# A change to a kernel

A Trainium2 kernel in raw Bass for eight cores. Each change is traced through the code before it is run; then its result is given, and at the end why.

## The inputs

The reference program's inputs, by name, type and shape, before any split over the cores:

~~~text
L0_attn_x: float32 [8, 2048, 1024]
L0_attn_wq: float32 [1024, 128]
L0_attn_wk: float32 [1024, 128]
L0_attn_wv: float32 [1024, 128]
L0_attn_wo: float32 [128, 1024]
L0_ffn_router_weight: float32 [32, 1024]
L0_ffn_router_bias: float32 [32]
L0_ffn_gate_w: float32 [32, 512, 1024]
L0_ffn_up_w: float32 [32, 512, 1024]
L0_ffn_down_w: float32 [32, 1024, 512]
L0_ffn_shared_gate_w: float32 [1024, 1024]
L0_ffn_shared_up_w: float32 [1024, 1024]
L0_ffn_shared_down_w: float32 [1024, 1024]
~~~

## The kernel

This version passes the check below. Parts that the changes do not touch are left out, as marked.

~~~python
import numpy as np
import concourse.bass as bass
import concourse.mybir as mybir
from concourse.bass_utils import run_bass_kernel_spmd
from concourse.bass import IndirectOffsetOnAxis
from contextlib import ExitStack
F32 = mybir.dt.float32
BF16 = mybir.dt.bfloat16
I32 = mybir.dt.int32
U32 = mybir.dt.uint32
AF = mybir.ActivationFunctionType
ALU = mybir.AluOpType
AX = mybir.AxisListType
SCALE_ATT = 1.0 / (128.0 ** 0.5)
NEG_BIG = -1.0e30
T = 2048
NR = 32
H, I, DH, SH_I = 1024, 512, 128, 1024
NE = NR + 2
TT = T // 128
NTW = 512
NNT = T // NTW
KC = H // 128
IC = I // 128
NSUB = NTW // 128
NSCHED = (4 * T) // 128 + 32
NL = 4
PL = NSCHED // NL
XB = 3
SEM_NAMES = (
    "s_x0", "s_x1", "s_x2", "s_x3", "s_bias", "s_w", "s_rw", "s_pool", "s_pe", "s_dve", "dv",
    "ln_mv", "ln_rs", "ln_sc", "ln_x", "ln_tr", "ln_cp", "ln_st0", "ln_st1",
    "rt_mm", "rt_sg", "rt_sel", "rt_rk", "rt_ab", "rt_r", "rt_row",
    "w_sh0", "w_sh1",
    "sh_g", "sh_u", "sh_act", "sh_mul", "sh_d", "sh_acc",
    "sp_x0", "sp_x1", "sp_x2", "sp_tr", "sp_xt",
    "sp_wg0", "sp_wg1", "sp_wg2", "sp_wg3",
    "sp_g", "sp_u", "sp_act", "sp_mul", "sp_th", "sp_ht", "sp_d", "sp_ev",
    "sp_st0", "sp_st1", "sp_st2", "sp_st3",
    "mg_ld0", "mg_ld1", "mg_acc",
    "at_pj", "at_pc", "at_sc", "at_nms", "at_ex", "at_rs", "at_tr", "at_tc",
    "at_cx", "at_cs", "at_ct", "at_cc", "at_o", "at_oc",
    "y_st",
)
class Tick:
    def __init__(self, sem):
        self.sem = sem
        self.n = 0
    def __call__(self, ins):
        ins.then_inc(self.sem, 1)
        self.n += 1
        return self.n
def build_program():
    nc = bass.Bass("TRN2", target_bir_lowering=False)
    x_in = nc.dram_tensor("x", [T, H], F32, kind="ExternalInput").ap()
    wq_in = nc.dram_tensor("wq", [H, DH], F32, kind="ExternalInput").ap()
    wk_in = nc.dram_tensor("wk", [H, DH], F32, kind="ExternalInput").ap()
    wv_in = nc.dram_tensor("wv", [H, DH], F32, kind="ExternalInput").ap()
    wo_in = nc.dram_tensor("wo", [DH, H], F32, kind="ExternalInput").ap()
    rw_in = nc.dram_tensor("rw", [128, KC * 32], F32, kind="ExternalInput").ap()
    rb_in = nc.dram_tensor("rb", [32], F32, kind="ExternalInput").ap()
    wall_in = nc.dram_tensor("wall", [NR * 128, 12288], F32, kind="ExternalInput").ap()
    wsh_in = nc.dram_tensor("wsh", [2, 128, 12288], F32, kind="ExternalInput").ap()
    y_out = nc.dram_tensor("y", [T, H], F32, kind="ExternalOutput").ap()
    xln_d = nc.dram_tensor("xln_d", [T, 1024], BF16, kind="Internal").ap()
    pout_d = nc.dram_tensor("pout_d", [4 * T, 1024], F32, kind="Internal").ap()
    ctx = ExitStack()
    S = {n: ctx.enter_context(nc.semaphore(n)) for n in SEM_NAMES}
    def sb(name, shape, dt):
        return ctx.enter_context(nc.sbuf_tensor(name, shape, dt))
    def psum(name, shape, dt):
        return ctx.enter_context(nc.psum_tensor(name, shape, dt))
    x_sb = sb("x_sb", [128, TT * 1024], F32)
    xfm = sb("xfm", [128, KC * T], BF16)
    xln = sb("xln", [128, 2 * 1024], BF16)
    wT_sb = [sb(f"wT{b}", [128, 12288], BF16) for b in range(3)]
    wL = [w[:, 0:12288] for w in wT_sb] + [xfm[:, 0:12288]]
    mgb = [wT_sb[b][:, 0:8192].bitcast(F32) for b in (0, 2)]
    xg2 = sb("xg2", [128, 1024], BF16)
    xgT = sb("xgT", [128, 2 * 1024], BF16)
    sG = sb("sG", [128, IC * NTW], BF16)
    hfm = sb("hfm", [128, IC * NTW], BF16)
    xg = [xln[:, 0:1024], xln[:, 1024:2048], xg2[:, :]]
    hb = [sG[:, 1024:1536], sG[:, 1536:2048]]
    hT = [hfm[:, 0:512], hfm[:, 512:1024]]
    qfm = wT_sb[1][:, 0 * T:1 * T]
    kfm = wT_sb[1][:, 1 * T:2 * T]
    vtm = wT_sb[1][:, 2 * T:3 * T]
    ctxfm = wT_sb[1][:, 3 * T:4 * T]
    wqb, wkb, wvb, wob = (wT_sb[1][:, 4 * T + 1024 * a:4 * T + 1024 * (a + 1)]
                          for a in range(4))
    arow2 = [xln[:, 0:T], sG[:, 0:T]]
    aT = hfm[:, 0:T]
    ctxscr = sb("ctxscr", [128, 128], BF16)
    rwT = sb("rwT", [128, KC * 32], BF16)
    bias_row = sb("bias_row", [1, 32], F32)
    bias_bc = sb("bias_bc", [128, 32], F32)
    ones1 = sb("ones1", [1, 128], F32)
    ident = sb("ident", [128, 128], BF16)
    maskc = sb("maskc", [128, 128], F32)
    bnscr = sb("bnscr", [128, 24], F32)
    mv = sb("mv", [128, 2 * TT], F32)
    rstd = sb("rstd", [128, TT], F32)
    nmrs = sb("nmrs", [128, TT], F32)
    lnt1 = sb("lnt1", [128, TT], F32)
    iota_m = sb("iota_m", [128, 128], BF16)
    iota_j = sb("iota_j", [128, NSCHED], BF16)
    tril4 = sb("tril4", [128, 16], F32)
    ones128 = sb("ones128", [128, 128], BF16)
    mx8 = sb("mx8", [128, 8 * TT], F32)
    ix8 = sb("ix8", [128, 8 * TT], U32)
    gsm = [sb(f"gsm{i}", [128, 64], F32) for i in range(4)]
    wsum = sb("wsum", [128, TT], F32)
    nti = sb("nti", [128, 32], I32)
    ntf = sb("ntf", [128, 32], F32)
    scan = [sb(f"scan{i}", [128, 48], F32) for i in range(2)]
    dhi = sb("dhi", [128, 4 * TT], BF16)
    dlo = sb("dlo", [128, 4 * TT], BF16)
    didx = sb("didx", [128, 4 * TT], I32)
    rsum = sb("rsum", [128, NSCHED], F32)
    rzero = sb("rzero", [128, NSCHED], F32)
    ATS = []
    for ci in range(2):
        ATS.append({nm: sb(f"at_{nm}{ci}", [128, wdt], F32) for nm, wdt in (
            ("part", 4), ("nm", 1), ("nms", 1), ("sum", 1), ("rinv", 1))})
    spool = sb("spool", [128, 2048], F32)
    xtail = xfm[:, 12288:16384].bitcast(F32)
    mixsc = [spool[:, 0:1024], spool[:, 1024:2048], xtail[:, 0:1024], xtail[:, 1024:2048]]
    triu128 = sb("triu128", [128, 128], BF16)
    selbf = sb("selbf", [128, 512], BF16)
    jcol = sb("jcol", [128, 1], F32)
    dst4i = sb("dst4i", [128, 4 * TT], I32)
    e4f = sb("e4f", [128, 4 * TT], F32)
    w4a = sb("w4a", [128, 4 * TT], F32)
    iota_e = sb("iota_e", [128, 32], F32)
    rowi = sb("rowi", [128, NSCHED], I32)
    srow = sb("srow", [128, NSCHED], I32)
    rq = sb("rq", [128, NSCHED], I32)
    rqf = sb("rqf", [128, NSCHED], F32)
    kval = sb("kval", [128, 4 * TT], BF16)
    idxwi = sb("idxwi", [128, NSCHED], I32)
    pGU = [psum(f"pgu{i}", [128, 512], F32) for i in range(4)]
    pD0 = psum("pd0", [128, 512], F32)
    pD1 = psum("pd1", [128, 512], F32)
    pT = psum("pt", [128, 1024], BF16)
    pXb = psum("px", [128, 1024], BF16)
    pX = pXb[:, :].bitcast(F32)
    pD = (pD0, pD1)
    pL = (pT, pXb)
    xfm3 = xfm[:, :].rearrange("p (c t) -> p c t", c=KC)
    mv2 = mv[:, :].rearrange("p (t two) -> p t two", two=2)
    wr = wT_sb[1][:, :].bitcast(F32)
    scores = wr[:, 0:512]
    sfc = wr[:, 512:1024]
    rt0 = wr[:, 1024:1536]
    rt1 = wr[:, 1536:2048]
    oh = wr[:, 2048:4096]
    prod = wr[:, 4096:6144]
    dstf = gsm[0]
    cmp_j = wr[:, 512:512 + 32 * NSCHED]
    schedf = wr[:, 3584:3584 + NSCHED]
    schede = wr[:, 3712:3712 + NSCHED]
    oha = [wT_sb[1][:, 8192 + 512 * i:8192 + 512 * (i + 1)] for i in range(2)]
    ohb = [wT_sb[1][:, 9216 + 768 * i:9216 + 768 * (i + 1)] for i in range(2)]
    pTf = pT[:, :].bitcast(F32)
    pCnt = pTf[:, 0:32]
    pR = pTf[:, 64:64 + 2 * NSCHED]
    def pe_setup(te):
        te.wait_ge(S["s_pool"], POOL_CONSTS)
        te.wait_ge(S["s_bias"], 16)
        te.matmul(pX[:, 0:32], ones1[0:1, :], bias_row[0:1, :],
                  start=True, stop=True).then_inc(S["s_pe"], 1)
        te.wait_ge(S["s_dve"], 1)
        te.wait_ge(S["s_rw"], 16)
    def pe_ln_tile(te, n, t):
        m = TT * n + t
        xl = xln[:, 1024 * (t % 2):1024 * (t % 2 + 1)]
        te.wait_ge(S["ln_x"], m + 1)
        if m >= 2:
            te.wait_ge(S["ln_cp"], m - 1)
        for kk in range(KC):
            i_ = te.transpose(pL[t % 2][:, 128 * kk:128 * (kk + 1)],
                              xl[:, 128 * kk:128 * (kk + 1)], ident[:, :])
        i_.then_inc(S["ln_tr"], 1)
    def pe_routing(te, inv):
        te.wait_ge(S["ln_cp"], TT * (2 * inv + 1))
        for t in range(TT):
            for kk in range(KC):
                i_ = te.matmul(pX[:, 32 * t:32 * (t + 1)],
                               xfm[:, T * kk + 128 * t:T * kk + 128 * (t + 1)],
                               rwT[:, 32 * kk:32 * (kk + 1)],
                               start=(kk == 0), stop=(kk == KC - 1))
        i_.then_inc(S["rt_mm"], 1)
    def pe_rank(te, inv):
        te.wait_ge(S["rt_sel"], inv + 1)
        te.wait_ge(S["rt_sg"], inv + 1)
        te.wait_ge(S["ln_cp"], TT * (2 * inv + 1))
        te.matmul(pX[:, 0:512], triu128[:, :], selbf[:, 0:512], start=True, stop=False)
        for t in range(TT - 1):
            n = TT - 1 - t
            te.matmul(pX[:, 32 * (t + 1):512].rearrange("p (n e) -> p n e", e=32), ones128[:, :],
                      selbf[:, 32 * t:32 * (t + 1)].unsqueeze(1).broadcast_to([128, n, 32]),
                      start=False, stop=(t == TT - 2))
        for t in range(TT):
            i_ = te.matmul(pCnt, ones128[:, :], selbf[:, 32 * t:32 * (t + 1)],
                           start=(t == 0), stop=(t == TT - 1))
        i_.then_inc(S["rt_rk"], 1)
    def pe_rows(te, inv, t):
        te.wait_ge(S["rt_ab"], TT * inv + t + 1)
        for k in range(4):
            i_ = te.matmul(pR, oha[t % 2][:, 128 * k:128 * (k + 1)],
                           ohb[t % 2][:, 192 * k:192 * (k + 1)],
                           start=(t == 0 and k == 0), stop=(t == TT - 1 and k == 3))
        i_.then_inc(S["rt_r"], 1)
# ... lines 215 to 249 left out
                        te.wait_ge(S["sh_acc"], 8 * blk_ + gi - 1)
                    for c in range(IC):
                        o = 8192 + 1024 * c + 512 * h2
                        i_ = te.matmul(
                            pb[:, 0:512],
                            hfm[:, NTW * c + 128 * s_:NTW * c + 128 * (s_ + 1)],
                            wT[:, o:o + 512], start=(c == 0), stop=(c == IC - 1))
                    i_.then_inc(S["sh_d"], 1)
                if a == 0 and nt == 0:
                    pe_rank(te, inv)
        te.wait_ge(S["sh_acc"], 64 * (inv + 1))
        te.wait_ge(S["rt_row"], inv + 1)
    def pe_sp_xtr(te, inv, k):
        J = NSCHED * inv + k
        te.wait_ge(S[f"sp_x{k % XB}"], 16 * ((NSCHED // XB) * inv + k // XB + 1))
        te.wait_ge(S["sp_xt"], J)
        for kk in range(KC):
            i_ = te.transpose(pT[:, 128 * kk:128 * (kk + 1)],
                              xg[k % XB][:, 128 * kk:128 * (kk + 1)], ident[:, :])
        i_.then_inc(S["sp_tr"], 1)
    def pe_sp_htr(te, inv, k):
        J = NSCHED * inv + k
        te.wait_ge(S["sp_mul"], J + 1)
        te.wait_ge(S["sp_ht"], J)
        for c in range(IC):
            i_ = te.transpose(pXb[:, 128 * c:128 * (c + 1)],
                              hb[k % 2][:, 128 * c:128 * (c + 1)], ident[:, :])
        i_.then_inc(S["sp_th"], 1)
    def pe_sp_down(te, inv, k):
        J = NSCHED * inv + k
        b = k % NL
        te.wait_ge(S["sp_ht"], J + 1)
        for h2 in range(2):
            if 2 * J + h2 >= 2:
                te.wait_ge(S["sp_ev"], 2 * J + h2 - 1)
            for c in range(IC):
                o = 8192 + 1024 * c + 512 * h2
                i_ = te.matmul(pD[h2][:, 0:512], hT[k % 2][:, 128 * c:128 * (c + 1)],
                               wL[b][:, o:o + 512], start=(c == 0), stop=(c == IC - 1))
            i_.then_inc(S["sp_d"], 1)
    def pe_sparse(te, inv):
        pe_sp_xtr(te, inv, 0)
        for k in range(NSCHED):
            J = NSCHED * inv + k
            b = k % NL
            n_ = 16 * (PL * inv + k // NL + 1)
            xT = xgT[:, 1024 * (k % 2):1024 * (k % 2 + 1)]
            te.wait_ge(S["sp_xt"], J + 1)
            te.wait_ge(S[f"sp_wg{b}"], n_)
            if k >= 2:
                te.wait_ge(S["sp_act"], J - 1)
            for kk in range(KC):
                i_ = te.matmul(pGU[k % 2][:, 0:512], xT[:, 128 * kk:128 * (kk + 1)],
                               wL[b][:, 512 * kk:512 * (kk + 1)],
                               start=(kk == 0), stop=(kk == KC - 1))
            i_.then_inc(S["sp_g"], 1)
            if k >= 1:
                pe_sp_htr(te, inv, k - 1)
            if k >= 2:
                te.wait_ge(S["sp_mul"], J - 1)
            for kk in range(KC):
                i_ = te.matmul(pGU[2 + k % 2][:, 0:512], xT[:, 128 * kk:128 * (kk + 1)],
                               wL[b][:, 4096 + 512 * kk:4096 + 512 * (kk + 1)],
                               start=(kk == 0), stop=(kk == KC - 1))
            i_.then_inc(S["sp_u"], 1)
            if k + 1 < NSCHED:
                pe_sp_xtr(te, inv, k + 1)
            if k >= 1:
                pe_sp_down(te, inv, k - 1)
        pe_sp_htr(te, inv, NSCHED - 1)
        pe_sp_down(te, inv, NSCHED - 1)
    def pe_attention(te):
        te.wait_ge(S["ln_cp"], 2 * TT)
        te.wait_ge(S["s_w"], 64)
        for w, wb_ in enumerate((wqb, wkb)):
            for nt in range(NNT):
                te.wait_ge(S["at_pc"], NNT * w + nt)
                for kk in range(KC):
                    i_ = te.matmul(pGU[w][:, 0:NTW], wb_[:, 128 * kk:128 * (kk + 1)],
                                   xfm[:, T * kk + NTW * nt:T * kk + NTW * (nt + 1)],
                                   start=(kk == 0), stop=(kk == KC - 1))
                i_.then_inc(S["at_pj"], 1)
        for tg in range(4):
            te.wait_ge(S["at_pc"], 8 + tg)
            for ts_ in range(4):
                tt_ = 4 * tg + ts_
                for kk in range(KC):
                    i_ = te.matmul(pGU[2][:, 128 * ts_:128 * (ts_ + 1)],
                                   xfm[:, T * kk + 128 * tt_:T * kk + 128 * (tt_ + 1)],
                                   wvb[:, 128 * kk:128 * (kk + 1)],
                                   start=(kk == 0), stop=(kk == KC - 1))
# ... lines 341 to 347 left out
    def pe_at_out(te, t):
        for h2 in range(2):
            m = 2 * t + h2
            if m >= 2:
                te.wait_ge(S["at_oc"], m - 1)
            te.matmul(pD[h2][:, 0:512], ctxfm[:, 128 * t:128 * (t + 1)],
                      wob[:, 512 * h2:512 * (h2 + 1)],
                      start=True, stop=True).then_inc(S["at_o"], 1)
    def pe_at_scores(te, qi):
        for j in range(qi + 1):
            bk = j // 4
            if j % 4 == 0 and qi >= 1:
                te.wait_ge(S["at_ex"], EXPS[qi - 1] + min(bk, NBK[qi - 1] - 1) + 1)
            i_ = te.matmul(pGU[bk][:, 128 * (j % 4):128 * (j % 4 + 1)],
                           qfm[:, 128 * qi:128 * (qi + 1)], kfm[:, 128 * j:128 * (j + 1)],
                           start=True, stop=True)
        i_.then_inc(S["at_sc"], 1)
# ... lines 365 to 388 left out
        for inv in range(2):
# ... lines 390 to 406 left out
    def dve_setup(v, dv):
        dv(v.memset(scan[0][:, :], 0.0))
        dv(v.memset(scan[1][:, :], 0.0))
        v.wait_ge(S["s_pe"], 1)
        v.tensor_copy(out=bias_bc[:, :], in_=pX[:, 0:32]).then_inc(S["s_dve"], 1)
        v.wait_ge(S["s_dve"], 1)
    def dve_ln(v, dv, n):
        aggr = [dv.n, dv.n]
        for t in range(TT + 1):
            if t < TT:
# ... lines 417 to 432 left out
                v.tensor_scalar(out=lnt1[:, t:t + 1], in0=mv2[:, t, 1:2], scalar1=1e-5,
                                scalar2=None, op0=ALU.add).then_inc(S["ln_mv"], 1)
            if t >= 1:
                u = t - 1
# ... lines 437 to 439 left out
                v.scalar_tensor_tensor(out=nmrs[:, u:u + 1], in0=mv2[:, u, 0:1], scalar=-1.0,
                                       in1=rstd[:, u:u + 1], op0=ALU.mult,
                                       op1=ALU.mult).then_inc(S["ln_sc"], 1)
    def dve_select(v, dv, inv):
        sfc3 = sfc.rearrange("p (g j) -> p g j", j=8)
# ... lines 445 to 449 left out
        k = dv(v.tensor_tensor(
            out=sfc_te, in0=scores.rearrange("p (t e) -> p t e", e=32),
            in1=bias_bc[:, :].unsqueeze(1).broadcast_to([128, TT, 32]), op=ALU.add))
        v.wait_ge(dv.sem, k)
        k = dv(v.tensor_reduce(out=m1, in_=sfc3, axis=AX.X, op=ALU.max))
# ... lines 455 to 458 left out
        v.wait_ge(dv.sem, k)
        dv(v.tensor_reduce(out=cnt, in_=rt0_3, axis=AX.X, op=ALU.add))
        k = dv(v.scalar_tensor_tensor(out=rt1, in0=rt0, scalar=NEG_BIG, in1=sfc,
                                      op0=ALU.mult, op1=ALU.add))
        v.wait_ge(dv.sem, k)
        dv(v.tensor_reduce(out=m2, in_=rt1_3, axis=AX.X, op=ALU.max))
        k = dv(v.tensor_scalar(out=cnt, in0=cnt, scalar1=1.5, scalar2=NEG_BIG,
                               op0=ALU.is_lt, op1=ALU.mult))
        v.wait_ge(dv.sem, k)
        k = dv(v.tensor_tensor(out=cnt, in0=cnt, in1=m1, op=ALU.add))
        v.wait_ge(dv.sem, k)
        k = dv(v.tensor_tensor(out=m2, in0=m2, in1=cnt, op=ALU.max))
        v.wait_ge(dv.sem, k)
        k = dv(v.tensor_tensor(out=gs, in0=m1, in1=m2, op=ALU.add))
        v.wait_ge(dv.sem, k)
        gs3 = gs.rearrange("p (t g) -> p t g", g=4)
# ... lines 475 to 478 left out
        dv(v.tensor_tensor(out=gt4, in0=other, in1=own, op=ALU.is_gt))
        k = dv(v.tensor_tensor(out=eq4, in0=other, in1=own, op=ALU.is_equal))
        v.wait_ge(dv.sem, k)
        k = dv(v.tensor_tensor(
            out=rt1[:, 0:256].rearrange("p (t h) -> p t h", h=16),
            in0=rt1[:, 0:256].rearrange("p (t h) -> p t h", h=16),
            in1=tril4[:, :].unsqueeze(1).broadcast_to([128, TT, 16]), op=ALU.mult))
        v.wait_ge(dv.sem, k)
        k = dv(v.tensor_tensor(out=rt0[:, 0:256], in0=rt0[:, 0:256], in1=rt1[:, 0:256],
                               op=ALU.add))
        v.wait_ge(dv.sem, k)
        k = dv(v.tensor_reduce(out=cnt, in_=rt0[:, 0:256].rearrange("p (g h) -> p g h", h=4),
                               axis=AX.X, op=ALU.add))
        v.wait_ge(dv.sem, k)
        k = dv(v.tensor_scalar(out=cnt, in0=cnt, scalar1=1.5, scalar2=None, op0=ALU.is_lt))
        v.wait_ge(dv.sem, k)
        k = dv(v.tensor_tensor(out=rt1_3, in0=sfc3,
                               in1=cnt.unsqueeze(2).broadcast_to([128, 64, 8]),
                               op=ALU.mult))
        v.wait_ge(dv.sem, k)
        for t in range(TT):
# ... lines 500 to 514 left out
        with nc.allow_low_precision(reason="sums of 0 and 1 up to 4 are exact"):
            v.tensor_reduce(out=selbf[:, :].rearrange("p (t e) -> p t e", e=32),
                            in_=oh.rearrange("p (t k e) -> p t e k", k=4, e=32),
                            axis=AX.X, op=ALU.add).then_inc(S["rt_sel"], 1)
    def dve_weigh(v, dv, inv):
        oh4 = oh.rearrange("p (t k e) -> p t k e", k=4, e=32)
        prod4 = prod.rearrange("p (t k e) -> p t k e", k=4, e=32)
        sc4 = scores.rearrange("p (t e) -> p t e", e=32).unsqueeze(2)
        k = dv(v.tensor_tensor(out=prod4, in0=oh4, in1=sc4.broadcast_to([128, TT, 4, 32]),
                               op=ALU.mult))
        v.wait_ge(dv.sem, k)
        k = dv(v.tensor_reduce(out=w4a[:, :], in_=prod.rearrange("p (c e) -> p c e", e=32),
                               axis=AX.X, op=ALU.add))
        v.wait_ge(dv.sem, k)
        k = dv(v.tensor_reduce(out=wsum[:, :],
                               in_=w4a[:, :].rearrange("p (t k) -> p t k", k=4),
                               axis=AX.X, op=ALU.add))
        v.wait_ge(dv.sem, k)
        k = dv(v.tensor_scalar(out=wsum[:, :], in0=wsum[:, :], scalar1=1e-20, scalar2=None,
                               op0=ALU.add))
        v.wait_ge(dv.sem, k)
        k = dv(v.reciprocal(out=wsum[:, :], in_=wsum[:, :]))
        v.wait_ge(dv.sem, k)
        w4_3 = w4a[:, :].rearrange("p (t k) -> p t k", k=4)
        k = dv(v.scalar_tensor_tensor(
            out=w4_3, in0=w4_3, scalar=1.25,
            in1=wsum[:, :].unsqueeze(2).broadcast_to([128, TT, 4]),
            op0=ALU.mult, op1=ALU.mult))
    def dve_place(v, dv, inv):
        v.wait_ge(S["rt_rk"], inv + 1)
        k = dv(v.tensor_scalar(out=nti[:, :], in0=pCnt, scalar1=127.0, scalar2=None,
                               op0=ALU.add))
        v.wait_ge(dv.sem, k)
        k = dv(v.tensor_scalar(out=nti[:, :], in0=nti[:, :], scalar1=7, scalar2=None,
                               op0=ALU.arith_shift_right))
        v.wait_ge(dv.sem, k)
# ... lines 551 to 553 left out
        for n, sh in enumerate((1, 2, 4, 8, 16)):
            v.wait_ge(dv.sem, k)
            src, dst = scan[n % 2], scan[(n + 1) % 2]
            k = dv(v.tensor_tensor(out=dst[:, 16:48], in0=src[:, 16:48],
                                   in1=src[:, 16 - sh:48 - sh], op=ALU.add))
        v.wait_ge(dv.sem, k)
        k = dv(v.tensor_tensor(out=ntf[:, :], in0=scan[1][:, 16:48], in1=ntf[:, :],
                               op=ALU.subtract))
        v.wait_ge(dv.sem, k)
        k = dv(v.tensor_scalar(out=ntf[:, :], in0=ntf[:, :], scalar1=128.0, scalar2=None,
                               op0=ALU.mult))
        v.wait_ge(dv.sem, k)
        k = dv(v.tensor_tensor(
            out=rt0.rearrange("p (t e) -> p t e", e=32),
            in0=pX[:, 0:512].rearrange("p (t e) -> p t e", e=32),
            in1=ntf[:, :].unsqueeze(1).broadcast_to([128, TT, 32]), op=ALU.add))
        v.wait_ge(dv.sem, k)
        k = dv(v.tensor_tensor(
            out=prod.rearrange("p (t k e) -> p t k e", k=4, e=32),
            in0=oh.rearrange("p (t k e) -> p t k e", k=4, e=32),
            in1=rt0.rearrange("p (t e) -> p t e", e=32).unsqueeze(2).broadcast_to(
                [128, TT, 4, 32]), op=ALU.mult))
        v.wait_ge(dv.sem, k)
        k = dv(v.tensor_reduce(out=dstf[:, :], in_=prod.rearrange("p (c e) -> p c e", e=32),
                               axis=AX.X, op=ALU.add))
        v.wait_ge(dv.sem, k)
        k = dv(v.tensor_copy(out=dst4i[:, :], in_=dstf[:, :]))
        v.wait_ge(dv.sem, k)
        k = dv(v.tensor_scalar(out=didx[:, :], in0=dst4i[:, :], scalar1=7, scalar2=None,
                               op0=ALU.arith_shift_right))
        v.wait_ge(dv.sem, k)
        k = dv(v.tensor_copy(out=dhi[:, :], in_=didx[:, :]))
        v.wait_ge(dv.sem, k)
        k = dv(v.tensor_scalar(out=didx[:, :], in0=dst4i[:, :], scalar1=127, scalar2=None,
                               op0=ALU.bitwise_and))
        v.wait_ge(dv.sem, k)
        k = dv(v.tensor_copy(out=dlo[:, :], in_=didx[:, :]))
        v.wait_ge(dv.sem, k)
    def dve_onehot(v, dv, inv, t):
        p = t % 2
        b4 = ohb[p].rearrange("p (k h j) -> p k h j", k=4, h=2)
        if t >= 2:
            v.wait_ge(S["rt_r"], TT * inv + t - 1)
        k = dv(v.tensor_tensor(
            out=b4[:, :, 0, :], in0=iota_j[:, :].unsqueeze(1).broadcast_to([128, 4, NSCHED]),
            in1=dhi[:, 4 * t:4 * (t + 1)].unsqueeze(2).broadcast_to([128, 4, NSCHED]),
            op=ALU.is_equal))
        dv(v.tensor_tensor(
            out=oha[p].rearrange("p (k m) -> p k m", k=4),
            in0=iota_m[:, :].unsqueeze(1).broadcast_to([128, 4, 128]),
            in1=dlo[:, 4 * t:4 * (t + 1)].unsqueeze(2).broadcast_to([128, 4, 128]),
            op=ALU.is_equal))
        v.wait_ge(dv.sem, k)
        k = dv(v.tensor_tensor(
            out=b4[:, :, 1, :], in0=b4[:, :, 0, :],
            in1=kval[:, 4 * t:4 * (t + 1)].unsqueeze(2).broadcast_to([128, 4, NSCHED]),
            op=ALU.mult))
        v.wait_ge(dv.sem, k)
        v.tensor_scalar(out=b4[:, :, 0, :], in0=b4[:, :, 0, :], scalar1=jcol[:, 0:1],
                        scalar2=None, op0=ALU.mult).then_inc(S["rt_ab"], 1)
    def dve_slots(v, dv, inv):
        v.wait_ge(S["rt_ab"], TT * (inv + 1))
        k = dv(v.tensor_tensor(
            out=cmp_j.rearrange("p (j e) -> p j e", e=32),
            in0=scan[1][:, 16:48].unsqueeze(1).broadcast_to([128, NSCHED, 32]),
            in1=iota_j[:, :].unsqueeze(2).broadcast_to([128, NSCHED, 32]), op=ALU.is_le))
        v.wait_ge(dv.sem, k)
        k = dv(v.tensor_reduce(out=schedf, in_=cmp_j.rearrange("p (j e) -> p j e", e=32),
                               axis=AX.X, op=ALU.add))
        dv(v.memset(schede, 0.0))
        v.wait_ge(dv.sem, k)
        k = dv(v.tensor_scalar(out=schedf, in0=schedf, scalar1=128.0, scalar2=jcol[:, 0:1],
                               op0=ALU.mult, op1=ALU.add))
        v.wait_ge(dv.sem, k)
        for l in range(NL):
            k = dv(v.tensor_tensor(out=schede[:, PL * l + 1:PL * (l + 1)],
                                   in0=schedf[:, PL * l + 1:PL * (l + 1)],
                                   in1=schedf[:, PL * l:PL * (l + 1) - 1], op=ALU.is_equal))
        v.wait_ge(dv.sem, k)
        dv(v.scalar_tensor_tensor(out=idxwi[:, :], in0=schede, scalar=65536.0, in1=schedf,
                                  op0=ALU.mult, op1=ALU.add))
        v.wait_ge(S["rt_r"], TT * (inv + 1))
        k = dv(v.tensor_scalar(out=rzero[:, :], in0=pR[:, NSCHED:2 * NSCHED], scalar1=0.0,
                               scalar2=100000.0, op0=ALU.is_equal, op1=ALU.mult))
        v.wait_ge(dv.sem, k)
        k = dv(v.tensor_copy(out=rq[:, :], in_=pR[:, NSCHED:2 * NSCHED]))
        v.wait_ge(dv.sem, k)
        k = dv(v.tensor_scalar(out=rq[:, :], in0=rq[:, :], scalar1=2, scalar2=None,
                               op0=ALU.arith_shift_right))
        dv(v.tensor_scalar(out=rsum[:, :], in0=pR[:, NSCHED:2 * NSCHED], scalar1=128.0,
                           scalar2=-512.0, op0=ALU.mult, op1=ALU.add))
        v.wait_ge(dv.sem, k)
        k = dv(v.tensor_copy(out=rqf[:, :], in_=rq[:, :]))
        v.wait_ge(dv.sem, k)
        dv(v.tensor_scalar(out=rqf[:, :], in0=rqf[:, :], scalar1=128.0, scalar2=-128.0,
                           op0=ALU.mult, op1=ALU.add))
        k = dv(v.tensor_tensor(out=rzero[:, :], in0=rzero[:, :], in1=pR[:, 0:NSCHED],
                               op=ALU.add))
        v.wait_ge(dv.sem, k)
        k = dv(v.tensor_tensor(out=srow[:, :], in0=rsum[:, :], in1=rzero[:, :], op=ALU.add))
        v.wait_ge(dv.sem, k)
        v.tensor_tensor(out=rowi[:, :], in0=rqf[:, :], in1=rzero[:, :],
                        op=ALU.add).then_inc(S["rt_row"], 1)
    def dve_shared(v, dv, inv):
        for a in range(2):
            for nt in range(NNT):
                blk_ = (2 * inv + a) * NNT + nt
                for c in range(IC):
                    i = IC * blk_ + c
                    if a == 0 and nt in (1, 2):
                        for t in range(8 * nt - 8 + 2 * c, 8 * nt - 6 + 2 * c):
                            dve_onehot(v, dv, inv, t)
                    v.wait_ge(S["sh_u"], i + 1)
                    v.wait_ge(S["sh_act"], i + 1)
                    if c == 0 and blk_ >= 1:
                        v.wait_ge(S["sh_d"], 8 * blk_)
                    v.tensor_mul(out=hfm[:, NTW * c:NTW * (c + 1)],
                                 in0=pGU[2 * (c % 2) + 1][:, 0:NTW],
                                 in1=sG[:, NTW * c:NTW * (c + 1)]).then_inc(S["sh_mul"], 1)
                for gi in range(2 * NSUB):
                    D = 8 * blk_ + gi
                    t_tile = NSUB * nt + gi // 2
                    h2 = gi % 2
                    xsub = x_sb[:, 1024 * t_tile + 512 * h2:1024 * t_tile + 512 * (h2 + 1)]
                    v.wait_ge(S["sh_d"], D + 1)
                    if a == 1:
                        v.wait_ge(S["sh_acc"], D - 31)
                    v.scalar_tensor_tensor(out=xsub, in0=pD[gi % 2][:, 0:512], scalar=0.5,
                                           in1=xsub, op0=ALU.mult,
                                           op1=ALU.add).then_inc(S["sh_acc"], 1)
                if a == 0 and nt == 0:
                    dve_weigh(v, dv, inv)
# ... lines 686 to 688 left out
    def dve_sp_xt(v, inv, k):
        J = NSCHED * inv + k
        v.wait_ge(S["sp_tr"], J + 1)
        if k >= 2:
            v.wait_ge(S["sp_u"], J - 1)
        v.tensor_copy(out=xgT[:, 1024 * (k % 2):1024 * (k % 2 + 1)],
                      in_=pT[:, 0:1024]).then_inc(S["sp_xt"], 1)
    def dve_sp_ht(v, inv, k):
        J = NSCHED * inv + k
        v.wait_ge(S["sp_th"], J + 1)
        if k >= 2:
            v.wait_ge(S["sp_d"], 2 * (J - 1))
        v.tensor_copy(out=hT[k % 2], in_=pXb[:, 0:512]).then_inc(S["sp_ht"], 1)
    def dve_sparse(v, inv):
        dve_sp_xt(v, inv, 0)
        for k in range(NSCHED):
            J = NSCHED * inv + k
            q = k % 2
            if k >= 1:
                dve_sp_ht(v, inv, k - 1)
            v.wait_ge(S["sp_u"], J + 1)
            v.wait_ge(S["sp_act"], J + 1)
            if k >= 2:
                v.wait_ge(S["sp_th"], J - 1)
            v.tensor_mul(out=hb[q], in0=pGU[2 + q][:, 0:512],
                         in1=sG[:, 512 * q:512 * (q + 1)]).then_inc(S["sp_mul"], 1)
            if k + 1 < NSCHED:
                dve_sp_xt(v, inv, k + 1)
        dve_sp_ht(v, inv, NSCHED - 1)
    def dve_merge(v, inv, t):
        xt = x_sb[:, 1024 * t:1024 * (t + 1)]
        b = t % 2
        v.wait_ge(S[f"mg_ld{b}"], 16 * ((TT // 2) * inv + t // 2 + 1))
        for k in range(4):
            M = 4 * t + k
            if 4 * TT * inv + M >= 1:
                v.wait_ge(S["mg_acc"], 4 * TT * inv + M)
            v.scalar_tensor_tensor(out=xt, in0=mgb[b][:, 1024 * k:1024 * (k + 1)],
                                   scalar=w4a[:, M:M + 1], in1=xt, op0=ALU.mult,
                                   op1=ALU.add).then_inc(S["mg_acc"], 1)
    def dve_attention(v, dv):
        for i in range(12):
# ... lines 731 to 745 left out
    def dve_at_add(v, t):
        for h2 in range(2):
            xsub = x_sb[:, 1024 * t + 512 * h2:1024 * t + 512 * (h2 + 1)]
            v.wait_ge(S["at_o"], 2 * t + h2 + 1)
            v.tensor_add(out=xsub, in0=xsub, in1=pD[h2][:, 0:512]).then_inc(S["at_oc"], 1)
    def dve_at_soft(v, dv, qi):
        nb = NBK[qi]
        AT = ATS[qi % 2]
# ... lines 754 to 764 left out
        v.tensor_scalar(out=AT["nms"][:, :], in0=AT["nm"][:, :], scalar1=SCALE_ATT,
                        scalar2=None, op0=ALU.mult).then_inc(S["at_nms"], 1)
        v.wait_ge(S["at_ex"], EXPS[qi + 1])
        k = dv(v.reduce_sum(out=AT["sum"][:, :], in_=arow2[qi % 2][:, 0:128 * (qi + 1)],
# ... lines 769 to 771 left out
    def dve_at_ctx(v, qi):
        AT = ATS[qi % 2]
# ... lines 774 to 780 left out
        v.tensor_scalar(out=ctxscr[:, :], in0=pX[:, 0:128], scalar1=AT["rinv"][:, 0:1],
                        scalar2=None, op0=ALU.mult).then_inc(S["at_cs"], 1)
        v.wait_ge(S["at_ct"], qi + 1)
        v.tensor_copy(out=ctxfm[:, 128 * qi:128 * (qi + 1)],
                      in_=pT[:, 0:128]).then_inc(S["at_cc"], 1)
    def dve_program(v):
        dv = Tick(S["dv"])
        dve_setup(v, dv)
        for inv in range(2):
# ... lines 790 to 823 left out
    def act_routing(s, inv):
        s.wait_ge(S["rt_mm"], inv + 1)
        s.activation(out=scores, in_=pX[:, 0:32 * TT],
                     func=AF.Sigmoid).then_inc(S["rt_sg"], 1)
    def act_shared(s, inv):
        for i in range(32 * inv, 32 * (inv + 1)):
            c = i % 4
            s.wait_ge(S["sh_g"], i + 1)
            if i >= 4:
                s.wait_ge(S["sh_mul"], i - 3)
            s.activation(out=sG[:, NTW * c:NTW * (c + 1)], in_=pGU[2 * (c % 2)][:, 0:NTW],
                         func=AF.Silu).then_inc(S["sh_act"], 1)
    def act_sp_ev(s, inv, k):
        J = NSCHED * inv + k
        q = k % 4
        for h2 in range(2):
            s.wait_ge(S["sp_d"], 2 * J + h2 + 1)
            if k >= 4:
                s.wait_ge(S[f"sp_st{q}"], 16 * ((NSCHED // 4) * inv + k // 4))
            s.copy(out=mixsc[q][:, 512 * h2:512 * (h2 + 1)],
                   in_=pD[h2][:, 0:512]).then_inc(S["sp_ev"], 1)
    def act_sparse(s, inv):
        for k in range(NSCHED):
            J = NSCHED * inv + k
            q = k % 2
            s.wait_ge(S["sp_g"], J + 1)
            if k >= 2:
                s.wait_ge(S["sp_mul"], J - 1)
            s.activation(out=sG[:, 512 * q:512 * (q + 1)], in_=pGU[q][:, 0:512],
                         func=AF.Silu).then_inc(S["sp_act"], 1)
            if k >= 1:
                act_sp_ev(s, inv, k - 1)
        act_sp_ev(s, inv, NSCHED - 1)
    def act_attention(s):
        for qi in range(TT):
            AT = ATS[qi % 2]
# ... lines 860 to 871 left out
    def act_program(s):
        for inv in range(2):
            act_ln(s, 2 * inv)
            act_routing(s, inv)
            act_shared(s, inv)
            act_sparse(s, inv)
            if inv == 0:
                act_ln(s, 1)
                act_attention(s)
    def pool_setup(g):
        g.dma_start(out=rwT[:, :], in_=rw_in).then_inc(S["s_rw"], 16)
        g.wait_ge(S["s_x1"], 16)
        for a in range(2):
            g.dma_start(out=wT_sb[2 * a][:, :], in_=wsh_in[a]).then_inc(S[f"w_sh{a}"], 16)
        n = Tick(S["s_pool"])
        n(g.memset(ident[:, :], 0.0))
        n(g.memset(maskc[:, :], 0.0))
        n(g.memset(triu128[:, :], 0.0))
        n(g.memset(ones1[:, :], 1.0))
        n(g.memset(ones128[:, :], 1.0))
        n(g.memset(tril4[:, :], 1.0))
        n(g.iota(iota_m[:, :], [[1, 128]], base=0, channel_multiplier=0,
                 allow_small_or_imprecise_dtypes=True))
        n(g.iota(iota_j[:, :], [[1, NSCHED]], base=0, channel_multiplier=0,
                 allow_small_or_imprecise_dtypes=True))
        n(g.iota(jcol[:, :], [[1, 1]], base=0, channel_multiplier=1,
                 allow_small_or_imprecise_dtypes=True))
        n(g.iota(iota_e[:, :], [[1, 32]], base=0, channel_multiplier=0,
                 allow_small_or_imprecise_dtypes=True))
        n(g.memset(wT_sb[1][:, :], 0.0))
        n(g.memset(xg2[:, :], 0.0))
        n(g.iota(kval[:, :], [[1, 4 * TT]], base=4, channel_multiplier=0,
                 allow_small_or_imprecise_dtypes=True))
        g.wait_ge(S["s_pool"], n.n)
        n(g.affine_select(out=ident[:, :], in_=ident[:, :], compare_op=ALU.not_equal,
                          fill=1.0, base=0, pattern=[[-1, 128]], channel_multiplier=1))
        n(g.affine_select(out=maskc[:, :], in_=maskc[:, :], compare_op=ALU.is_ge,
                          fill=NEG_BIG, base=0, pattern=[[-1, 128]], channel_multiplier=1))
        n(g.affine_select(out=tril4[:, :], in_=tril4[:, :], compare_op=ALU.is_gt,
                          fill=0.0, base=0, pattern=[[1, 4], [-1, 4]], channel_multiplier=0))
        n(g.affine_select(out=triu128[:, :], in_=triu128[:, :], compare_op=ALU.is_ge,
                          fill=1.0, base=0, pattern=[[-1, 128]], channel_multiplier=1))
        g.wait_ge(S["s_pool"], n.n)
    def pool_sp_x(g, inv, k, bound):
        b = k % XB
        j = PL * (k % NL) + k // NL
        if k >= XB:
            g.wait_ge(S["sp_tr"], NSCHED * inv + k - XB + 1)
        g.indirect_dma_start(
            out=xg[b], out_offset=None, in_=xln_d,
            in_offset=IndirectOffsetOnAxis(rowi[:, j:j + 1], 0),
            bounds_check=bound["tok"], oob_is_err=False).then_inc(S[f"sp_x{b}"], 16)
    def pool_sp_w(g, k, bound):
        b = k % NL
        j = PL * b + k // NL
        g.indirect_dma_start(
            out=wL[b], out_offset=None, in_=wall_in,
            in_offset=IndirectOffsetOnAxis(idxwi[:, j:j + 1], 0),
            bounds_check=bound["wc"], oob_is_err=False).then_inc(S[f"sp_wg{b}"], 16)
    def pool_sp_out(g, inv, k, bound):
        j = PL * (k % NL) + k // NL
        g.wait_ge(S["sp_ev"], 2 * (NSCHED * inv + k + 1))
        g.indirect_dma_start(
            out=pout_d, out_offset=IndirectOffsetOnAxis(srow[:, j:j + 1], 0),
            in_=mixsc[k % 4], in_offset=None, bounds_check=bound["out"],
            oob_is_err=False).then_inc(S[f"sp_st{k % 4}"], 16)
    def pool_sparse(g, inv, bound):
        g.wait_ge(S["rt_row"], inv + 1)
        for p in range(2):
            g.wait_ge(S[f"ln_st{p}"], 16 * (TT // 2) * (inv + 1))
        for k in range(XB):
            pool_sp_x(g, inv, k, bound)
        for k in range(NL):
            if k == 0:
                g.wait_ge(S["sh_d"], 64 * inv + 32)
            elif k == 2:
                g.wait_ge(S["sh_d"], 64 * inv + 64)
            pool_sp_w(g, k, bound)
        pool_sp_x(g, inv, XB, bound)
        for m in range(NSCHED):
            J = NSCHED * inv + m
            if m + NL < NSCHED:
                pool_sp_x(g, inv, m + NL, bound)
            if m >= 1:
                if m - 1 + NL < NSCHED:
                    g.wait_ge(S["sp_d"], 2 * J)
                    pool_sp_w(g, m - 1 + NL, bound)
                pool_sp_out(g, inv, m - 1, bound)
        pool_sp_out(g, inv, NSCHED - 1, bound)
        if inv == 0:
            for w_in, w_sb_ in ((wq_in, wqb), (wk_in, wkb), (wv_in, wvb)):
                g.dma_start(out=w_sb_,
                            in_=w_in.rearrange("(c p) d -> p c d",
                                               p=128)).then_inc(S["s_w"], 16)
            g.dma_start(out=wob, in_=wo_in).then_inc(S["s_w"], 16)
            g.wait_ge(S["mg_acc"], 4 * TT)
            for a in range(2):
                g.dma_start(out=wT_sb[2 * a][:, :],
                            in_=wsh_in[a]).then_inc(S[f"w_sh{a}"], 16)
    def pool_program(g):
        pool_setup(g)
        bound = {"out": g.to_reg(4 * T - 1), "tok": g.to_reg(T - 1),
                 "wc": g.to_reg(NR * 128 - 1)}
        for inv in range(2):
            pool_sparse(g, inv, bound)
    def sp_ln(sy, n):
        for t in range(TT):
            p = t % 2
            sy.wait_ge(S["ln_x"], TT * n + t + 1)
            if n == 2 and t == 0:
                sy.wait_ge(S["sp_tr"], NSCHED)
            sy.dma_start(out=xln_d[128 * t:128 * (t + 1), :],
                         in_=xln[:, 1024 * p:1024 * (p + 1)]).then_inc(S[f"ln_st{p}"], 16)
    def sp_merge(sy, inv):
        for q in range(4):
            sy.wait_ge(S[f"sp_st{q}"], 16 * (NSCHED // 4) * (inv + 1))
        for t in range(TT):
            b = t % 2
            if t >= 2:
                sy.wait_ge(S["mg_acc"], 4 * (TT * inv + t - 1))
            sy.dma_start(out=mgb[b].rearrange("p (k f) -> p k f", k=4),
                         in_=pout_d[512 * t:512 * (t + 1), :].rearrange(
                             "(k p) f -> p k f", p=128)).then_inc(S[f"mg_ld{b}"], 16)
            if inv == 1 and t >= 2:
                sp_y(sy, t - 2)
        if inv == 1:
            for t in (TT - 2, TT - 1):
                sy.wait_ge(S["mg_acc"], 4 * (TT + t + 1))
                sp_y(sy, t)
    def sp_y(sy, t):
        sy.dma_start(out=y_out[128 * t:128 * (t + 1), :],
                     in_=x_sb[:, 1024 * t:1024 * (t + 1)]).then_inc(S["y_st"], 16)
    def sp_program(sy):
        sy.dma_start(out=bias_row[:, :],
                     in_=rb_in.rearrange("(o e) -> o e", o=1)).then_inc(S["s_bias"], 16)
        for q in range(4):
            sy.dma_start(out=x_sb[:, 4096 * q:4096 * (q + 1)],
                         in_=x_in[512 * q:512 * (q + 1), :].rearrange(
                             "(t p) f -> p t f", p=128)).then_inc(S[f"s_x{q}"], 16)
        for inv in range(2):
            sp_ln(sy, 2 * inv)
            sp_merge(sy, inv)
        sy.wait_ge(S["y_st"], 16 * TT)
    POOL_CONSTS = 17
    NBK = [(qi + 4) // 4 for qi in range(TT)]
    EXPS = [sum(NBK[:qi]) for qi in range(TT + 1)]
    NTG = [(qi + 8) // 8 for qi in range(TT)]
    TGS = [sum(NTG[:qi]) for qi in range(TT + 1)]
    with nc.Block() as blk:
        @blk.sync
        def _(eng):
            sp_program(eng)
        @blk.tensor
        def _(eng):
            pe_program(eng)
        @blk.vector
        def _(eng):
            dve_program(eng)
        @blk.scalar
        def _(eng):
            act_program(eng)
        @blk.gpsimd
        def _(eng):
            pool_program(eng)
    ctx.close()
    return nc
def _fold(w):
    e, k, n = w.shape
    return w.reshape(e, k // 128, 128, n).transpose(0, 2, 1, 3).reshape(e, 128, -1)
def _weights(gate, up, down):
    return np.concatenate([_fold(w.transpose(0, 2, 1)) for w in (gate, up, down)], axis=2)
def kernel(**inputs):
# ... lines 1044 to 1049 left out
    common = {
        "wq": a["L0_attn_wq"], "wk": a["L0_attn_wk"], "wv": a["L0_attn_wv"],
        "wo": a["L0_attn_wo"], "rb": a["L0_ffn_router_bias"],
        "rw": _fold(a["L0_ffn_router_weight"].T[None])[0],
        "wsh": _weights(sg, su, sd),
    }
    common["wall"] = wall.reshape(NR * 128, 12288)
    common = {k: np.ascontiguousarray(v) for k, v in common.items()}
    x = np.ascontiguousarray(a["L0_attn_x"])
# ... lines 1059 to 1062 left out
~~~

## The check

Each version is built for the chip and then run in the instruction-level simulator with its race detector on. The run must end, and the outputs must be finite and agree with the reference within bounds. A version can fail by a data race, a semaphore race, a deadlock, NaN or inf, wrong values, a read of memory that it has not written, or a refusal by the build. The simulator fills memory that was never written with NaN and refuses most reads of bytes that still belong to an earlier tile. The race detector takes semaphore waits and drains, with what follows from them, as order. Queue order serves between TensorE's matmuls and transposes, except in the row-tile case below; on another engine it does not order a compute instruction's write after an earlier compute instruction's read, whatever the distance. It also counts as data races, when nothing orders them, two engines on one PSUM bank and 32-partition quadrant, reads included; two matmuls from different row tiles of one tiling mode into one bank and quadrant; and two Pool instructions in which different Q7 cores both read or both write the same 16 partitions, the cores being counted from each operand's start partition. A wait on an engine's compute instruction covers its earlier compute instructions. Most reads of SBUF or PSUM bytes last written under another tensor's name are refused, padding included.

## Change 1, to the kernel above

~~~diff
--- before.py
+++ after.py
@@ -25,13 +25,14 @@
 NSUB = NTW // 128
 NSCHED = (4 * T) // 128 + 32
 NL = 4
+NCACHE = (7, 20)
 PL = NSCHED // NL
 XB = 3
 SEM_NAMES = (
     "s_x0", "s_x1", "s_x2", "s_x3", "s_bias", "s_w", "s_rw", "s_pool", "s_pe", "s_dve", "dv",
     "ln_mv", "ln_rs", "ln_sc", "ln_x", "ln_tr", "ln_cp", "ln_st0", "ln_st1",
     "rt_mm", "rt_sg", "rt_sel", "rt_rk", "rt_ab", "rt_r", "rt_row",
-    "w_sh0", "w_sh1",
+    "w_sh0", "w_sh1", "w_cv",
     "sh_g", "sh_u", "sh_act", "sh_mul", "sh_d", "sh_acc",
     "sp_x0", "sp_x1", "sp_x2", "sp_tr", "sp_xt",
     "sp_wg0", "sp_wg1", "sp_wg2", "sp_wg3",
@@ -62,6 +63,7 @@
     wall_in = nc.dram_tensor("wall", [NR * 128, 12288], F32, kind="ExternalInput").ap()
     wsh_in = nc.dram_tensor("wsh", [2, 128, 12288], F32, kind="ExternalInput").ap()
     y_out = nc.dram_tensor("y", [T, H], F32, kind="ExternalOutput").ap()
+    wcache = nc.dram_tensor("wcache", [NCACHE[1] * 128, 12288], BF16, kind="Internal").ap()
     xln_d = nc.dram_tensor("xln_d", [T, 1024], BF16, kind="Internal").ap()
     pout_d = nc.dram_tensor("pout_d", [4 * T, 1024], F32, kind="Internal").ap()
     ctx = ExitStack()
@@ -133,6 +135,7 @@
     e4f = sb("e4f", [128, 4 * TT], F32)
     w4a = sb("w4a", [128, 4 * TT], F32)
     iota_e = sb("iota_e", [128, 32], F32)
+    idxci = sb("idxci", [128, NSCHED], I32)
     rowi = sb("rowi", [128, NSCHED], I32)
     srow = sb("srow", [128, NSCHED], I32)
     rq = sb("rq", [128, NSCHED], I32)
@@ -292,7 +295,7 @@
         for k in range(NSCHED):
             J = NSCHED * inv + k
             b = k % NL
-            n_ = 16 * (PL * inv + k // NL + 1)
+            n_ = 32 * (PL * inv + k // NL + 1)
             xT = xgT[:, 1024 * (k % 2):1024 * (k % 2 + 1)]
             te.wait_ge(S["sp_xt"], J + 1)
             te.wait_ge(S[f"sp_wg{b}"], n_)
@@ -630,8 +633,14 @@
                                    in0=schedf[:, PL * l + 1:PL * (l + 1)],
                                    in1=schedf[:, PL * l:PL * (l + 1) - 1], op=ALU.is_equal))
         v.wait_ge(dv.sem, k)
-        dv(v.scalar_tensor_tensor(out=idxwi[:, :], in0=schede, scalar=65536.0, in1=schedf,
-                                  op0=ALU.mult, op1=ALU.add))
+        k = dv(v.scalar_tensor_tensor(out=schede, in0=schede, scalar=65536.0, in1=schedf,
+                                      op0=ALU.mult, op1=ALU.add))
+        v.wait_ge(dv.sem, k)
+        k = dv(v.tensor_scalar(out=schedf, in0=schedf, scalar1=128.0 * NCACHE[inv],
+                               scalar2=65536.0, op0=ALU.is_lt, op1=ALU.mult))
+        dv(v.tensor_copy(out=idxci[:, :], in_=schede))
+        v.wait_ge(dv.sem, k)
+        dv(v.tensor_tensor(out=idxwi[:, :], in0=schede, in1=schedf, op=ALU.add))
         v.wait_ge(S["rt_r"], TT * (inv + 1))
         k = dv(v.tensor_scalar(out=rzero[:, :], in0=pR[:, NSCHED:2 * NSCHED], scalar1=0.0,
                                scalar2=100000.0, op0=ALU.is_equal, op1=ALU.mult))
@@ -921,9 +930,17 @@
             out=xg[b], out_offset=None, in_=xln_d,
             in_offset=IndirectOffsetOnAxis(rowi[:, j:j + 1], 0),
             bounds_check=bound["tok"], oob_is_err=False).then_inc(S[f"sp_x{b}"], 16)
+    def pool_convert(g, lo, hi):
+        for e in range(lo, hi):
+            g.dma_start(out=wcache[128 * e:128 * (e + 1), :],
+                        in_=wall_in[128 * e:128 * (e + 1), :]).then_inc(S["w_cv"], 16)
     def pool_sp_w(g, k, bound):
         b = k % NL
         j = PL * b + k // NL
+        g.indirect_dma_start(
+            out=wL[b], out_offset=None, in_=wcache,
+            in_offset=IndirectOffsetOnAxis(idxci[:, j:j + 1], 0),
+            bounds_check=bound["ca"], oob_is_err=False).then_inc(S[f"sp_wg{b}"], 16)
         g.indirect_dma_start(
             out=wL[b], out_offset=None, in_=wall_in,
             in_offset=IndirectOffsetOnAxis(idxwi[:, j:j + 1], 0),
@@ -937,10 +954,12 @@
             oob_is_err=False).then_inc(S[f"sp_st{k % 4}"], 16)
     def pool_sparse(g, inv, bound):
         g.wait_ge(S["rt_row"], inv + 1)
+        bound["ca"] = bound["ca%d" % inv]
         for p in range(2):
             g.wait_ge(S[f"ln_st{p}"], 16 * (TT // 2) * (inv + 1))
         for k in range(XB):
             pool_sp_x(g, inv, k, bound)
+        g.wait_ge(S["w_cv"], 16 * NCACHE[inv])
         for k in range(NL):
             if k == 0:
                 g.wait_ge(S["sh_d"], 64 * inv + 32)
@@ -968,10 +987,13 @@
             for a in range(2):
                 g.dma_start(out=wT_sb[2 * a][:, :],
                             in_=wsh_in[a]).then_inc(S[f"w_sh{a}"], 16)
+            pool_convert(g, NCACHE[0], NCACHE[1])
     def pool_program(g):
         pool_setup(g)
+        pool_convert(g, 0, NCACHE[0])
         bound = {"out": g.to_reg(4 * T - 1), "tok": g.to_reg(T - 1),
-                 "wc": g.to_reg(NR * 128 - 1)}
+                 "wc": g.to_reg(NR * 128 - 1), "ca0": g.to_reg(NCACHE[0] * 128 - 1),
+                 "ca1": g.to_reg(NCACHE[1] * 128 - 1)}
         for inv in range(2):
             pool_sparse(g, inv, bound)
     def sp_ln(sy, n):
~~~

### Trace

1. The hunks, in order.
   - `NCACHE = (7, 20)` and semaphore `w_cv` are added.
   - `wcache`, an Internal DRAM tensor [2560, 12288] BF16, is added.
   - `idxci` [128, 96] I32 is added in SBUF.
   - `pe_sparse`: `n_` goes from 16 to 32 per slot on `sp_wg{b}`.
   - `dve_slots`: the masked index now stays in `schede`; `schedf` is rewritten as a cache mask; `idxci` and `idxwi` are formed from them.
   - `pool_convert` is added: DRAM-to-DRAM casts on `w_cv`.
   - `pool_sp_w`: a second gather, from `wcache`, goes into the same `wL[b]`.
   - `pool_sparse`: picks `bound["ca"]`, waits `w_cv`, and converts rows for the second invocation after the first.
   - `pool_program`: first conversion and two more registers.

2. SBUF space. `NSCHED` = 64 + 32 = 96, so `idxci` takes 384 bytes.
   - Large buffers: `x_sb` 65536, `xfm` 32768, `xln` 4096, three `wT` 73728, `xg2` 2048, `xgT`, `sG` and `hfm` 4096 each, `spool` 8192. That is 198656.
   - The rest, from `ctxscr` to `idxwi`, sums to about 11812, giving 210468 before the change and 210852 after it.
   - The Trainium skill puts usable SBUF at about 208 KiB, or 212992 bytes. Padding the few tiny tensors to 32 bytes adds about 250. It fits, by roughly 1.9 KB.

3. `w_cv` counts. Before the first sparse pass, `pool_convert(g, 0, 7)` issues 7 DMAs of 16, so 112. The wait is 16 * 7 = 112, the full sum; no partial count is taken as completion of one DMA. The second call adds 13 * 16 = 208, giving 320 = 16 * 20. Those 13 are issued after the first wait in Pool program order, so they cannot help meet 112. The wait depends on nothing but the DMAs, so no cycle arises.

4. Legality of the conversion. F32 to BF16 is a cast during DMA, which the Trainium skill's DMA page allows only from GpSimd; `g.dma_start` is GpSimd. The 128-row slices have matching shapes [128, 12288]. The gather from `wcache` is then BF16 to BF16, and the rounding has merely moved from the load to the conversion.

5. DVE chain.
   - `schedf` = 128e + p, and `schede` is 1 where a slot repeats its lane predecessor.
   - The in-place `scalar_tensor_tensor` makes `schede` = 65536 * repeat + 128e + p, followed by a wait on `k`.
   - `schedf` is then overwritten, which needs the previous read of `schedf` finished; that wait covers it.
   - `tensor_copy` to `idxci` reads the settled `schede`. The next wait uses the `k` of the `tensor_scalar`, not of the copy; the following `tensor_tensor` needs only `schede` and the new `schedf`, so it suffices.
   - `idxci` must be complete before Pool reads it. The `rt_row` increment is on a later DVE instruction, and a wait on it covers earlier ones. Ordered.

6. Overlap of scratch. `schedf` is `wr` columns 3584 to 3680, `schede` 3712 to 3808, `cmp_j` ends at 3584, and `oha` starts at `wr` 4096. All lie in `wT_sb[1]` = `wL[1]`, whose first gather follows the `rt_row` wait, after every new DVE read. No clash.

7. Index values, first invocation, `ca` bound 895, `wc` bound 4095.
   - e = 0, p = 5, first in lane: `idxci` = 5, gathered; `idxwi` = 65541, dropped.
   - e = 6, p = 127: `idxci` = 895, gathered; `idxwi` = 66431, dropped.
   - e = 7, p = 0: `idxci` = 896, dropped; mask 0, `idxwi` = 896, gathered.
   - Repeat of e = 3: `idxci` = 65920, dropped; `idxwi` = 131456, dropped; `wL[b]` keeps the earlier load.
   - e = 32: 4096 or more, dropped by both.
   - Second invocation, e = 19, p = 127: 2559 equals `ca1`. Exact in fp32, below 2^24.
   
   So exactly one gather carries each needed row. Rows 896 and up of `wcache`, unwritten in the first pass, are never fetched.

8. `sp_wg{b}` counts. Each slot posts 16 + 16. For k = 0 the wait is 32; for k = 4, 64; for k = 92 in the first pass, 32 * 24 = 768; the second pass ends at 1536. The pair for k + 4 is issued only after `sp_d` reaches 2(J+1) for slot k, hence after PE passed its own 32. At every wait the only increments outstanding are those it requires in full, so no other DMA can fill the count. A gather with every row dropped must still post 16; passing repeats already relied on that.

9. Do the two gathers race on `wL[b]`? They sit next to each other on Pool with no wait between, and the Trainium skill says two DMAs through one engine are not ordered.
   - By actual bytes, step 7 shows that each partition row is written by at most one of them, since the mask partitions the experts at `NCACHE`.
   - By the static `out=wL[b]` pattern, they overlap entirely.
   - `pool_sp_out` gives related evidence: scatters into `pout_d` for adjacent slots sit on different `sp_st` semaphores, with only `sp_ev` before each, and both name all of `pout_d`. They pass, so rows chosen at run time are not all counted as one static block there. That is the indirect side, whereas here the shared operand is the direct side.
   
   Overlap in real bytes is absent; how the detector records dropped rows is the residual doubt.

10. Write after read on `wL[b]` and `wcache`. Both gathers follow the same `sp_d` or `sh_d` wait inside the loops, so the earlier matmuls are done before either writes. The second `pool_convert` writes rows 896 to 2559 after `mg_acc` reaches 64, which follows every gather through `sp_wg`, `sp_d`, `sp_ev`, `sp_st` and `mg_ld`. Reads and writes are also in disjoint rows. Closed twice over.

11. Second-pass rewrite of `idxci`. DVE rewrites it in the second `dve_slots`, after `dve_merge`'s last adds; those needed all first-pass stores, so the gathers using `idxci` had landed. The exact placement is in omitted lines of `dve_shared` and `dve_program`, but `idxci` is written in the same function as `idxwi`, between waits printed here.

12. Weighing. Counts, bounds, index arithmetic, space and ordering close. The riskiest new access is the second, unordered gather into `wL[b]`; the mask line `scalar1=128.0 * NCACHE[inv]` with bound `NCACHE * 128 - 1` makes the written rows disjoint. The forecast is a pass, with a data race on `wL[b]` as the main alternative.

Verdict before the run: it passes the check (chance of passing: 66 in 100).

### Result

The version failed with a data race.

~~~text
RaceCondition: Single-core race (core 0)
WRITE(wT0) without proper synchronization with prior op WRITE(wT0) that updates sp_wg0 to 16, but this WRITE only waited on sp_wg0 >= 0. Both are SDMA packets (numbered per (queue, engine) ring, over the whole run, in the order their producers registered them): prior is packets on SWDGE queue 0 (qPoolDynamic) engines 0,1,2,3,4,5,6,7,8,9,10,11,12,13,14,15 (#13 on engine 0); current is packets on SWDGE queue 0 (qPoolDynamic) engines 0,1,2,3,4,5,6,7,8,9,10,11,12,13,14,15 (#14 on engine 0): same ring (engine 0), but no packet from #13 up to (not including) #14 carries DMB or WB, and a bit on the l [cut]
Prior Instruction I-19535 :  PL DMACopy out=[dt.bfloat16@wT0_set:[[12288, 128], [1, 12288]]] in=[dt.bfloat16@wcache_set:[[12288, 2560], [1, 12288]], dt.int32@idxci_set:[[96, 128], [1, 1]], R[Pool_val_895_19523]] queue=qPoolDynamic mode=Copy oob_is_err=False cce_op=AluOpType.bypass single_packet=False ant_dge_precooked=False  update:S[sp_wg0]+=16
Current Instruction I-19536 :  PL DMACopy out=[dt.bfloat16@wT0_set:[[12288, 128], [1, 12288]]] in=[dt.float32@wall_set:[[12288, 4096], [1, 12288]], dt.int32@idxwi_set:[[96, 128], [1, 1]], R[Pool_val_4095_19521]] queue=qPoolDynamic mode=Copy oob_is_err=False cce_op=AluOpType.bypass single_packet=False ant_dge_precooked=False  update:S[sp_wg0]+=16
~~~

## Trying a fix

The message, cut after "a bit on the l", names two writes of wT0. The prior one is packet #13 on engine 0, the gather from `wcache` that raises sp_wg0 to 16; the current one is #14, the gather from `wall`, which waited only on sp_wg0 >= 0. Both come from `pool_sp_w` for k = 0, and both name all of `wL[0]`. Change 1 put the first gather there with no wait after it. Masked rows, the argument of step 9, do not order the two destinations. One ring leaves a later write unordered after an earlier write. A repair has to let the first gather land before the second is issued, for every slot. A second semaphore would not order the writes. A wait inside `pool_sp_w` serves both call sites, but its count needs `inv`.

~~~diff
--- before.py
+++ after.py
@@ -935,5 +935,5 @@
             g.dma_start(out=wcache[128 * e:128 * (e + 1), :],
                         in_=wall_in[128 * e:128 * (e + 1), :]).then_inc(S["w_cv"], 16)
-    def pool_sp_w(g, k, bound):
+    def pool_sp_w(g, inv, k, bound):
         b = k % NL
         j = PL * b + k // NL
@@ -942,4 +942,5 @@
             in_offset=IndirectOffsetOnAxis(idxci[:, j:j + 1], 0),
             bounds_check=bound["ca"], oob_is_err=False).then_inc(S[f"sp_wg{b}"], 16)
+        g.wait_ge(S[f"sp_wg{b}"], 32 * (PL * inv + k // NL) + 16)
         g.indirect_dma_start(
             out=wL[b], out_offset=None, in_=wall_in,
@@ -966,5 +967,5 @@
             elif k == 2:
                 g.wait_ge(S["sh_d"], 64 * inv + 64)
-            pool_sp_w(g, k, bound)
+            pool_sp_w(g, inv, k, bound)
         pool_sp_x(g, inv, XB, bound)
         for m in range(NSCHED):
@@ -975,5 +976,5 @@
                 if m - 1 + NL < NSCHED:
                     g.wait_ge(S["sp_d"], 2 * J)
-                    pool_sp_w(g, m - 1 + NL, bound)
+                    pool_sp_w(g, inv, m - 1 + NL, bound)
                 pool_sp_out(g, inv, m - 1, bound)
         pool_sp_out(g, inv, NSCHED - 1, bound)
~~~

The wait asks for 16 at k = 0, 48 at k = 4 and 784 at the second pass's first slot. Earlier pairs have landed by then, through `sp_d`, and the second gather's increment follows the wait, so the count is exact. It depends only on a DMA already issued, so no deadlock arises, and the tensor engine's multiples of 32 stay right. The remaining risk is a fault in the `wcache` conversion or its reads that the race hid. Chance of passing: 87 in 100.

The patched version passed the check.

The pass confirms that the wait orders the two gathers in every slot and that the conversion and its reads hid no second fault; the patched version was not run on a chip. It orders more than the bytes need, since the masks keep the written rows apart. It gives up the overlap of the pair and holds Pool's later work. With the gathers split, the wait in the loop of `pool_sparse` could stand after `pool_sp_out`, with the second gather behind it.

## Why change 1 failed

The rule that decides is that later writes on a ring are not ordered after earlier ones, while a semaphore wait orders them. The Trainium skill's DMA page, which step 9 cites, says the same of two DMAs through one engine. Before the change each slot had one gather, and within a pass the next into the same buffer followed the `sp_d` wait, whose count PE raises only after waiting on `sp_wg`.

On a chip, likely only the checker objects. By the code's masks, and given that dropped rows write nothing, as the repeated slots already rely on, no row is written by both gathers. A chip run is not run.

The trace in hindsight. Step 9 went wrong. It found the exact pair, cited the rule that DMAs through one engine are not ordered, and then closed with "Overlap in real bytes is absent". It left how the detector records dropped rows as a doubt, and the forecast of a pass then relied on the detector seeing which rows a mask drops. The adjacent scatters in `pool_sp_out` were offered as support, but, as step 9 itself notes, they share the indexed DRAM side, so they say nothing about this pair.

Step 12 repeated the error by letting the mask line close a question about order. Step 8's counts are right for the version that failed, and the patched version keeps PE's 32 per slot, but they order PE after both gathers, not one gather after the other. Step 7 holds: its index values recount correctly. The data race was named as the main alternative, so the fault was seen and then excused.

To carry over. When a change adds a second DMA write, such as an indirect gather, into a buffer that an earlier DMA may still be writing, look for a wait, direct or through other waits, that covers the first DMA's full increment before the second is issued. Index masks that make the written rows disjoint did not count as order for this checker.
